# Graph layer: adjacency matmul, ReLU, residual add and layer norm

A Trainium2 kernel in raw Bass, and a series of changes to it. Each change is traced through the code, then its result is given.

The kernel first turns the item features and weights on the tensor engine and builds `h`, the 79 blocks of projected items, in SBUF. It then walks 19 tiles of 512 adjacency rows and one narrow tile of 288: the sync engine loads six column chunks per tile into three `raw` buffers, the vector engine transposes 32×32 squares into eight `adjT` slots, and the tensor engine accumulates 79 matmuls plus the user term into `acc[par]`. The scalar engine applies the ReLU with the user bias into `act_out`, takes the square root for the norm and issues the stores. The residual add and layer norm of one tile run on the vector engine between the transposes of the next tile, and those of the narrow tile after its own transposes. Counting semaphores order the engines against each other; `adjT_ready` and `adjT_used` each grow by 80 per tile.

## The reference

~~~python
import numpy as np
import jax
import jax.numpy as jnp
def _softmax(x, axis=-1):
    return jax.nn.softmax(x, axis=axis)
def _gelu(x):
    return jax.nn.gelu(x, approximate=True)
def _silu(x):
    return jax.nn.silu(x)
def _sigmoid(x):
    return jax.nn.sigmoid(x)
def _layernorm(x, axis=-1, eps=1e-05):
    m = jnp.mean(x, axis=axis, keepdims=True)
    v = jnp.var(x, axis=axis, keepdims=True)
    return (x - m) / jnp.sqrt(v + eps)
def _scatter_add(tgt, idx, src, axis=0):
    return tgt.at[idx].add(src)
def _segment_sum(src, seg, n):
    return jax.ops.segment_sum(src, seg, n)
kernel_name = 'mk_adj_resnorm_d1_adj_r2_f43521'
def setup_inputs(seed: int=0):
    np.random.seed(seed)
    _w = jnp.asarray
    def _rec_inputs():
        import jax
        import jax.numpy as jnp
        _gk = jax.random.key(seed)
        x = -8.776e-05 + 1 * jax.random.normal(jax.random.fold_in(_gk, 1), (10000, 128), jnp.float32)
        _w = (1.0 + jnp.arange(10000, dtype=jnp.float32)) ** (-0.5)
        _w = _w / _w.mean()
        _pij = jnp.clip(0.0008 * _w[:, None] * _w[None, :], 0.0, 1.0)
        _a = jax.random.uniform(jax.random.fold_in(_gk, 2), (10000, 10000)) < _pij
        _a = jnp.logical_or(_a, jnp.eye(10000, dtype=bool))
        _af = _a.astype(jnp.float32)
        _af = _af * jax.random.uniform(jax.random.fold_in(_gk, 3), (10000, 10000), jnp.float32, 0.05, 1)
        adj = _af
        return (x, adj)
    x, adj = _rec_inputs()
    def _L0_gnn_setup():
        import jax, jax.numpy as jnp
        import numpy as np
        N_USER = 10000
        N_ITEM = 10000
        HID = 128
        key = jax.random.key(seed)
        k1, k2, k3, k4, k5, k6, k7 = jax.random.split(key, 7)
        scale = 1.0 / np.sqrt(HID)
        return {'user_feat': jax.random.normal(k1, (N_USER, HID), dtype=jnp.float32), 'item_feat': jax.random.normal(k2, (N_ITEM, HID), dtype=jnp.float32), 'adj': jax.random.uniform(k3, (N_USER, N_ITEM), dtype=jnp.float32), 'W_item': jax.random.uniform(k4, (HID, HID), dtype=jnp.float32, minval=-scale, maxval=scale), 'b_item': jax.random.uniform(k5, (HID,), dtype=jnp.float32, minval=-scale, maxval=scale), 'W_user': jax.random.uniform(k6, (HID, HID), dtype=jnp.float32, minval=-scale, maxval=scale), 'b_user': jax.random.uniform(k7, (HID,), dtype=jnp.float32, minval=-scale, maxval=scale)}
    _L0_gnn_all = _L0_gnn_setup()
    _L0_gnn_in = {k: v for k, v in _L0_gnn_all.items() if k in ('item_feat', 'W_item', 'b_item', 'W_user', 'b_user')}
    del _L0_gnn_all
    return {'x': x, 'adj': adj, 'L0_gnn_item_feat': _L0_gnn_in['item_feat'], 'L0_gnn_W_item': _L0_gnn_in['W_item'], 'L0_gnn_b_item': _L0_gnn_in['b_item'], 'L0_gnn_W_user': _L0_gnn_in['W_user'], 'L0_gnn_b_user': _L0_gnn_in['b_user']}
def reference(x, adj, L0_gnn_item_feat, L0_gnn_W_item, L0_gnn_b_item, L0_gnn_W_user, L0_gnn_b_user):
    import jax
    import jax.numpy as jnp
    def _L0_gnn_ref(user_feat, item_feat, adj, W_item, b_item, W_user, b_user):
        import jax, jax.numpy as jnp
        import numpy as np
        N_USER = 10000
        N_ITEM = 10000
        HID = 128
        h = item_feat @ W_item.T + b_item
        b = user_feat @ W_user.T + b_user
        return jax.nn.relu(adj @ h + b)
    x = _layernorm(x + _L0_gnn_ref(x, L0_gnn_item_feat, adj, L0_gnn_W_item, L0_gnn_b_item, L0_gnn_W_user, L0_gnn_b_user), axis=-1)
    return x
_drawn_inputs = setup_inputs
def setup_inputs(seed=0):
    import zlib
    import numpy as np
    out = dict(_drawn_inputs(seed))
    spreads = {}
    factors = {}
    for name, (base, spread) in spreads.items():
        noise = np.random.default_rng([zlib.crc32(name.encode()), seed]).standard_normal(out[name].shape)
        drawn = base * np.exp(spread * noise) if base else spread * noise
        out[name] = jnp.asarray(drawn.astype(out[name].dtype))
    for name, factor in factors.items():
        out[name] = (out[name] * factor).astype(out[name].dtype)
    return out
~~~

## The kernel

This version passes the check below.

~~~python
from contextlib import ExitStack
import concourse.bass as bass
from concourse import mybir
FP32 = mybir.dt.float32
ALU = mybir.AluOpType
ACT = mybir.ActivationFunctionType
P = 128
SQ = 32
QUADS = P // SQ
N = 10000
D = 128
EPS = 1e-5
CHUNKS = 6
CB = 13
SEG = CB * SQ
REST = N - CHUNKS * CB * P
LAST_SEG = SEG + REST // QUADS
PAD_SEG = SEG + SQ
BLOCKS = CHUNKS * CB + 1
ROWS = 512
SETS = ROWS // SQ
FULL = N // ROWS
NARROW = -(-(N - FULL * ROWS) // SQ) * SQ
NARROW_AT = N - NARROW
DOUBLE = FULL * ROWS - NARROW_AT
TILES = FULL + 1
PAIRS = (FULL - 1) // 2
RAW = 3
SLOTS = 8
TURNS = -(-BLOCKS // SLOTS) * SLOTS
G = 4
GROUPS = -(-BLOCKS // G)
PE_TURN_OUT = 8
PE_TURN_X = 40
PE_ADD_X = 48
PE_SKEW = PE_TURN_OUT + 1
V_RESIDUAL, V_STATS, V_VAR, V_RSTD, V_NORM = 22, 24, 26, 32, 34
V_SKEW = V_NORM + 1
def chunk_of(k):
    return min(k // CB, CHUNKS - 1)
def seg_of(c):
    return LAST_SEG if c == CHUNKS - 1 else SEG
def col_of(c, a):
    return c * SEG * QUADS + a * seg_of(c)
def segments(rows):
    return [(q, min(P, rows - q * P)) for q in range(-(-rows // P))]
def build(nc, x, adj, item, w_item, b_item, w_user, b_user, out):
    ctx = ExitStack()
    with ctx:
        def sb(name, shape):
            return ctx.enter_context(nc.sbuf_tensor(name, shape, FP32))
        def ps(name, shape):
            return ctx.enter_context(nc.psum_tensor(name, shape, FP32))
        def sem(name):
            return ctx.enter_context(nc.semaphore(name))
        h = sb("h", [P, BLOCKS, D])
        raw = [sb(f"raw{i}", [P, SETS, PAD_SEG]) for i in range(RAW)]
        adjT = sb("adjT", [P, SLOTS, ROWS])
        ident = sb("ident", [P, P])
        w_raw = sb("w_raw", [P, 2, D])
        w_itemT = sb("w_itemT", [P, D])
        w_userT = sb("w_userT", [P, D])
        b_item_row = sb("b_item_row", [P, D])
        b_user_col = sb("b_user_col", [P, 1])
        eps_col = sb("eps_col", [P, 1])
        itemT = sb("itemT", [P, 2, G, P])
        x_nat = sb("x_nat", [P, 2, ROWS // P, D])
        xT = sb("xT", [P, ROWS])
        act_out = sb("act_out", [P, ROWS])
        y = sb("y", [P, ROWS // P, D])
        stats = sb("stats", [P, ROWS // P, 6])
        mv = sb("mv", [P, ROWS // P, 2])
        std = sb("std", [P, ROWS // P])
        rstd = sb("rstd", [P, ROWS // P])
        o = sb("o", [P, 2, ROWS // P, D])
        acc = [ps(f"acc{i}", [P, ROWS]) for i in range(2)]
        ps_t = [ps(f"ps_t{i}", [P, G, P]) for i in range(2)]
        ps_h = [ps(f"ps_h{i}", [P, G, D]) for i in range(2)]
        ps_x = ps("ps_x", [P, ROWS])
        ps_o = ps("ps_o", [P, ROWS // P, D])
        ident_zero = sem("ident_zero")
        ident_ready = sem("ident_ready")
        w_loaded = sem("w_loaded")
        bias_loaded = sem("bias_loaded")
        item_pad = sem("item_pad")
        item_loaded = [sem(f"item_loaded{c}") for c in range(CHUNKS)]
        item_rest_loaded = sem("item_rest_loaded")
        w_turned = sem("w_turned")
        w_ready = sem("w_ready")
        item_turned = sem("item_turned")
        itemT_ready = sem("itemT_ready")
        h_summed = sem("h_summed")
        h_ready = sem("h_ready")
        consts_set = sem("consts_set")
        pad_zeroed = sem("pad_zeroed")
        raw_loaded = [sem(f"raw_loaded{i}") for i in range(RAW)]
        adjT_ready = sem("adjT_ready")
        adjT_used = sem("adjT_used")
        x_loaded = [sem(f"x_loaded{i}") for i in range(2)]
        x_turned = sem("x_turned")
        xT_ready = sem("xT_ready")
        x_done = sem("x_done")
        relu_done = sem("relu_done")
        out_turned = sem("out_turned")
        y_ready = sem("y_ready")
        stats_ready = sem("stats_ready")
        var_ready = sem("var_ready")
        std_ready = sem("std_ready")
        rstd_ready = sem("rstd_ready")
        o_ready = sem("o_ready")
        out_stored = [sem(f"out_stored{i}") for i in range(2)]
        block = ctx.enter_context(nc.Block())
        def wait(eng, s, count):
            if not isinstance(count, int) or count > 0:
                eng.wait_ge(s, count)
        @block.sync
        def _(sp):
            def load_chunk(t, row0, rows, c):
                if c >= RAW:
                    wait(sp, adjT_ready, TURNS * t + CB * (c - RAW + 1))
                else:
                    wait(sp, adjT_ready, TURNS * (t - 1) + (TURNS if c + RAW == CHUNKS - 1 else CB * (c + RAW + 1)))
                for a in range(QUADS):
                    src = adj[bass.ds(row0, rows), col_of(c, a):col_of(c, a) + seg_of(c)]
                    sp.dma_start(raw[c % RAW][SQ * a:SQ * a + SQ, 0:rows // SQ, 0:seg_of(c)],
                                 src.rearrange("(r i) c -> i r c", i=SQ)).then_inc(raw_loaded[c % RAW], 16)
            def load_x(t, par, row0):
                wait(sp, y_ready, t - 1)
                sp.dma_start(x_nat[:, par, :, :],
                             x[bass.ds(row0, ROWS), :].rearrange("(q p) d -> p q d", p=P)
                             ).then_inc(x_loaded[par], 16)
            sp.dma_start(w_raw[:, 0, :], w_item).then_inc(w_loaded, 16)
            sp.dma_start(w_raw[:, 1, :], w_user).then_inc(w_loaded, 16)
            for c in range(CHUNKS):
                for a in range(QUADS):
                    rows = item[col_of(c, a):col_of(c, a) + SEG, :].rearrange("(b j) d -> j b d", j=SQ)
                    sp.dma_start(h[SQ * a:SQ * a + SQ, CB * c:CB * c + CB, :], rows).then_inc(item_loaded[c], 16)
                if c == 0:
                    sp.dma_start(b_item_row[:, :], b_item.rearrange("(o d) -> o d", o=1).to_broadcast([P, D])
                                 ).then_inc(bias_loaded, 16)
                    sp.dma_start(b_user_col[:, :], b_user.rearrange("(d o) -> d o", o=1)).then_inc(bias_loaded, 16)
            sp.wait_ge(item_pad, 1)
            for a in range(QUADS):
                first = col_of(CHUNKS - 1, a) + SEG
                sp.dma_start(h[SQ * a:SQ * a + REST // QUADS, BLOCKS - 1, :],
                             item[first:first + REST // QUADS, :]).then_inc(item_rest_loaded, 16)
            sp.wait_ge(pad_zeroed, 1)
            for c in range(RAW):
                load_chunk(0, 0, ROWS, c)
            load_x(0, 0, 0)
            with sp.Fori(0, PAIRS) as i:
                for par in range(2):
                    t = 2 * i + par
                    for c in range(RAW, CHUNKS):
                        load_chunk(t, ROWS * t, ROWS, c)
                    for c in range(RAW):
                        load_chunk(t + 1, ROWS * t + ROWS, ROWS, c)
                    load_x(t + 1, 1 - par, ROWS * t + ROWS)
            for c in range(RAW, CHUNKS):
                load_chunk(FULL - 1, ROWS * (FULL - 1), ROWS, c)
            for c in range(RAW):
                load_chunk(FULL, NARROW_AT, NARROW, c)
            wait(sp, y_ready, FULL - 1)
            for q, rows in segments(NARROW):
                sp.dma_start(x_nat[0:rows, FULL % 2, q, :],
                             x[NARROW_AT + P * q:NARROW_AT + P * q + rows, :]).then_inc(x_loaded[FULL % 2], 16)
            for c in range(RAW, CHUNKS):
                load_chunk(FULL, NARROW_AT, NARROW, c)
        @block.gpsimd
        def _(pool):
            nc.gpsimd.memset(ident[:, :], 0.0).then_inc(ident_zero, 1)
            pool.wait_ge(ident_zero, 1)
            nc.gpsimd.affine_select(out=ident[:, :], in_=ident[:, :], compare_op=ALU.not_equal, fill=1.0,
                                    base=0, pattern=[[-1, P]], channel_multiplier=1).then_inc(ident_ready, 1)
        @block.tensor
        def _(pe):
            def blocks(i, par, k0, k1, rows=ROWS, last_out=True):
                t = 2 * i + par
                for k in range(k0, k1):
                    if k == 0:
                        wait(pe, relu_done, t - 1)
                    pe.wait_ge(adjT_ready, TURNS * t + k + 1)
                    nc.tensor.matmul(acc[par][:, 0:rows], h[:, k, :], adjT[:, k % SLOTS, 0:rows],
                                     start=(k == 0), stop=(k == BLOCKS - 1)
                                     ).then_inc(adjT_used, TURNS - k if k == BLOCKS - 1 else 1)
                    if k == PE_TURN_OUT and last_out:
                        turn_out(t - 1, ROWS)
                    if k == PE_TURN_X:
                        pe.wait_ge(x_loaded[par], 16 * i + 16 * (1 if rows == ROWS else len(segments(rows))))
                        wait(pe, xT_ready, t)
                        for q, n in segments(rows):
                            last = nc.tensor.transpose(ps_x[:, P * q:P * q + n], x_nat[0:n, par, q, :],
                                                       ident[0:n, 0:n])
                        last.then_inc(x_turned, 1)
                    if k == PE_ADD_X:
                        pe.wait_ge(xT_ready, t + 1)
                        nc.tensor.matmul(acc[par][:, 0:rows], w_userT[:, :], xT[:, 0:rows],
                                         start=False, stop=False).then_inc(x_done, 1)
            def turn_out(t, rows):
                pe.wait_ge(relu_done, t + 1)
                wait(pe, y_ready, t)
                for q, n in segments(rows):
                    last = nc.tensor.transpose(ps_o[0:n, q, :], act_out[:, P * q:P * q + n], ident[:, :])
                last.then_inc(out_turned, 1)
            pe.wait_ge(ident_ready, 1)
            pe.wait_ge(w_loaded, 32)
            for n in range(2):
                nc.tensor.transpose(ps_t[1][:, n, :], w_raw[:, n, :], ident[:, :]).then_inc(w_turned, 1)
            def turn_items(g):
                pe.wait_ge(item_loaded[chunk_of(min(G * g + G, BLOCKS) - 1)], 16 * QUADS)
                if G * g + G >= BLOCKS:
                    pe.wait_ge(item_rest_loaded, 16 * QUADS)
                wait(pe, itemT_ready, g - 1)
                for j, k in enumerate(range(G * g, min(G * g + G, BLOCKS))):
                    last = nc.tensor.transpose(ps_t[g % 2][:, j, :], h[:, k, :], ident[:, :])
                last.then_inc(item_turned, 1)
            turn_items(0)
            pe.wait_ge(w_ready, 1)
            for g in range(GROUPS):
                if g + 1 < GROUPS:
                    turn_items(g + 1)
                pe.wait_ge(itemT_ready, g + 1)
                wait(pe, h_ready, g - 1)
                for j, k in enumerate(range(G * g, min(G * g + G, BLOCKS))):
                    last = nc.tensor.matmul(ps_h[g % 2][:, j, :], itemT[:, g % 2, j, :], w_itemT[:, :],
                                            start=True, stop=True)
                last.then_inc(h_summed, 1)
            pe.wait_ge(h_ready, GROUPS)
            blocks(0, 0, 0, PE_SKEW, last_out=False)
            with pe.Fori(0, PAIRS) as i:
                blocks(i, 0, PE_SKEW, BLOCKS)
                blocks(i, 1, 0, PE_SKEW)
                blocks(i, 1, PE_SKEW, BLOCKS)
                blocks(i + 1, 0, 0, PE_SKEW)
            blocks(PAIRS, 0, PE_SKEW, BLOCKS)
            blocks(PAIRS, 1, 0, BLOCKS, NARROW)
            turn_out(FULL, NARROW)
        @block.scalar
        def _(act):
            def move_xT(t, rows):
                wait(act, x_done, t)
                act.wait_ge(x_turned, t + 1)
                nc.scalar.copy(xT[:, 0:rows], ps_x[:, 0:rows]).then_inc(xT_ready, 1)
            def relu(t, par, rows):
                act.wait_ge(adjT_used, TURNS * t + TURNS)
                act.wait_ge(x_done, t + 1)
                wait(act, out_turned, t)
                nc.scalar.activation(act_out[:, 0:rows], acc[par][:, 0:rows], ACT.Relu,
                                     bias=b_user_col[:, 0:1]).then_inc(relu_done, 1)
            def root(t):
                act.wait_ge(var_ready, t + 1)
                wait(act, rstd_ready, t)
                nc.scalar.activation(std[:, :], mv[:, :, 1], ACT.Sqrt, bias=eps_col[:, 0:1]
                                     ).then_inc(std_ready, 1)
            def store(t, par, row0):
                act.wait_ge(o_ready, t + 1)
                act.dma_start(out[bass.ds(row0, ROWS), :].rearrange("(q p) d -> p q d", p=P),
                              o[:, par, :, :]).then_inc(out_stored[par], 16)
            act.wait_ge(w_turned, 2)
            nc.scalar.copy(w_itemT[:, :], ps_t[1][:, 0, :])
            nc.scalar.copy(w_userT[:, :], ps_t[1][:, 1, :]).then_inc(w_ready, 1)
            for g in range(GROUPS):
                n = min(G, BLOCKS - G * g)
                act.wait_ge(item_turned, g + 1)
                wait(act, h_summed, g - 1)
                nc.scalar.copy(itemT[:, g % 2, 0:n, :], ps_t[g % 2][:, 0:n, :]).then_inc(itemT_ready, 1)
            act.wait_ge(bias_loaded, 32)
            act.wait_ge(consts_set, 1)
            move_xT(0, ROWS)
            with act.Fori(0, PAIRS) as i:
                for par in range(2):
                    t = 2 * i + par
                    relu(t, par, ROWS)
                    root(t)
                    store(t, par, ROWS * t)
                    move_xT(t + 1, ROWS)
            relu(FULL - 1, 0, ROWS)
            root(FULL - 1)
            store(FULL - 1, 0, ROWS * (FULL - 1))
            move_xT(FULL, NARROW)
            relu(FULL, 1, NARROW)
            root(FULL)
            act.wait_ge(o_ready, FULL + 1)
            for q, n in segments(NARROW):
                lo = DOUBLE if q == 0 else 0
                act.dma_start(out[NARROW_AT + P * q + lo:NARROW_AT + P * q + n, :], o[lo:n, 1, q, :]
                              ).then_inc(out_stored[1], 16)
            act.wait_ge(out_stored[0], 16 * (PAIRS + 1))
            act.wait_ge(out_stored[1], 16 * PAIRS + 16 * len(segments(NARROW)))
        @block.vector
        def _(dve):
            def blocks(i, par, k0, k1, rows=ROWS, last_out=True):
                t = 2 * i + par
                for k in range(k0, k1):
                    c = chunk_of(k)
                    if k == CB * c:
                        fills = CHUNKS // RAW * t + c // RAW + 1
                        dve.wait_ge(raw_loaded[c % RAW], 16 * QUADS * fills)
                    wait(dve, adjT_used, TURNS * t + k - SLOTS + 1)
                    if k == V_VAR and last_out:
                        dve.wait_ge(stats_ready, t)
                    b = k - CB * c
                    turned = nc.vector.transpose(
                        adjT[:, k % SLOTS, 0:rows].rearrange("p (r i) -> p r i", i=SQ),
                        raw[c % RAW][:, 0:rows // SQ, SQ * b:SQ * b + SQ])
                    turned.then_inc(adjT_ready, TURNS - k if k == BLOCKS - 1 else 1)
                    if last_out:
                        finish(k, i if par == 1 else i - 1, 1 - par, ROWS)
            def finish(k, i, par, rows):
                t = 2 * i + par
                if k == V_RESIDUAL:
                    dve.wait_ge(out_turned, t + 1)
                    for q, n in segments(rows):
                        last = nc.vector.tensor_tensor(y[0:n, q, :], ps_o[0:n, q, :], x_nat[0:n, par, q, :], ALU.add)
                    last.then_inc(y_ready, 1)
                if k == V_STATS:
                    dve.wait_ge(y_ready, t + 1)
                    for q, n in segments(rows):
                        last = nc.vector.bn_stats(stats[0:n, q, :], y[0:n, q, :])
                    last.then_inc(stats_ready, 1)
                if k == V_VAR:
                    if isinstance(t, int):
                        dve.wait_ge(stats_ready, t + 1)
                    for q, n in segments(rows):
                        last = nc.vector.bn_aggr(mv[0:n, q, :], stats[0:n, q, :])
                    last.then_inc(var_ready, 1)
                if k == V_RSTD:
                    dve.wait_ge(std_ready, t + 1)
                    nc.vector.reciprocal(rstd[:, :], std[:, :]).then_inc(rstd_ready, 1)
                if k == V_NORM:
                    dve.wait_ge(rstd_ready, t + 1)
                    wait(dve, out_stored[par], 16 * i)
                    for q, n in segments(rows):
                        last = nc.vector.tensor_scalar(o[0:n, par, q, :], y[0:n, q, :], mv[0:n, q, 0:1],
                                                       rstd[0:n, q:q + 1], ALU.subtract, ALU.mult)
                    last.then_inc(o_ready, 1)
            nc.vector.memset(h[:, BLOCKS - 1, :], 0.0).then_inc(item_pad, 1)
            nc.vector.memset(raw[(CHUNKS - 1) % RAW][:, :, SEG:PAD_SEG], 0.0).then_inc(pad_zeroed, 1)
            nc.vector.memset(eps_col[:, :], EPS).then_inc(consts_set, 1)
            dve.wait_ge(bias_loaded, 32)
            for g in range(GROUPS):
                n = min(G, BLOCKS - G * g)
                dve.wait_ge(h_summed, g + 1)
                nc.vector.tensor_tensor(h[:, G * g:G * g + n, :], ps_h[g % 2][:, 0:n, :],
                                        b_item_row[:, :].rearrange("p (o d) -> p o d", o=1).to_broadcast([P, n, D]),
                                        ALU.add).then_inc(h_ready, 1)
            blocks(0, 0, 0, V_SKEW, last_out=False)
            with dve.Fori(0, PAIRS) as i:
                blocks(i, 0, V_SKEW, BLOCKS)
                blocks(i, 1, 0, V_SKEW)
                blocks(i, 1, V_SKEW, BLOCKS)
                blocks(i + 1, 0, 0, V_SKEW)
            blocks(PAIRS, 0, V_SKEW, BLOCKS)
            blocks(PAIRS, 1, 0, BLOCKS, NARROW)
            for k in (V_RESIDUAL, V_STATS, V_VAR, V_RSTD, V_NORM):
                finish(k, PAIRS, 1, NARROW)
_INS = ["x", "adj", "L0_gnn_item_feat", "L0_gnn_W_item", "L0_gnn_b_item", "L0_gnn_W_user", "L0_gnn_b_user"]
def kernel(**inputs):
    import numpy as _np
    import concourse.bacc as _bacc
    from concourse import mybir as _mybir
    from concourse.bass_utils import run_bass_kernel_spmd as _run
    nc = _bacc.Bacc("TRN2", target_bir_lowering=False, num_devices=1)
    arrays, args = {}, []
    for name in _INS:
        a = _np.ascontiguousarray(inputs[name])
        arrays[f"in_{name}_dram"] = a
        args.append(nc.dram_tensor(f"in_{name}_dram", a.shape, _mybir.dt.from_np(a.dtype), kind="ExternalInput").ap())
    args.append(nc.dram_tensor("out_0_dram", (N, D), _mybir.dt.float32, kind="ExternalOutput").ap())
    build(nc, *args)
    return _run(nc, [arrays], core_ids=[0]).results[0]["out_0_dram"]
~~~

## The check

Each version is built for the chip and then run in the instruction-level simulator with its race detector on. The run must end, and the outputs must be finite and agree with the reference within bounds. A version can fail by a data race (a PSUM bank conflict among them), a semaphore race, a deadlock, NaN or inf, wrong values, a read of memory that it has not written, or a refusal by the build. The simulator fills memory that was never written with NaN and refuses most reads of bytes that still belong to an earlier tile.

## Change 1, to the kernel above

~~~diff
--- before.py
+++ after.py
@@ -274,6 +274,7 @@
                     root(t)
                     store(t, par, ROWS * t)
                     move_xT(t + 1, ROWS)
+                    act.wait_ge(out_stored[par], 16 * i + 16)
             relu(FULL - 1, 0, ROWS)
             root(FULL - 1)
             store(FULL - 1, 0, ROWS * (FULL - 1))
@@ -329,7 +330,6 @@
                     nc.vector.reciprocal(rstd[:, :], std[:, :]).then_inc(rstd_ready, 1)
                 if k == V_NORM:
                     dve.wait_ge(rstd_ready, t + 1)
-                    wait(dve, out_stored[par], 16 * i)
                     for q, n in segments(rows):
                         last = nc.vector.tensor_scalar(o[0:n, par, q, :], y[0:n, q, :], mv[0:n, q, 0:1],
                                                        rstd[0:n, q:q + 1], ALU.subtract, ALU.mult)
~~~

The change takes the wait on `out_stored[par]` out of the vector engine's `V_NORM` step and places one on the scalar engine after `move_xT(t + 1, ROWS)` in the loop. Two things are to be checked: whether every `tensor_scalar` that rewrites `o[par]` is ordered after the store that reads it, and whether the scalar engine's new wait can always be met without work queued behind it.

`store(t, par, ...)` reads `o[:, par, :, :]`, and the next writer of that half is the `tensor_scalar` of tile `t + 2`. On the scalar engine `act.wait_ge(out_stored[par], 16 * i + 16)` now follows that store, and `root(t + 2)` comes later in the same stream. The vector engine's reciprocal for tile `t + 2` waits on `std_ready` >= `t + 3`, which that `root` raises, and `V_NORM` waits on the reciprocal through `rstd_ready`. The store has ended before the rewrite. Tiles 18 and 19 reuse the halves stored by tiles 16 and 17, whose waits at `i` = 8 ask for 144.

Each store adds 16 to its half's semaphore, so after the store of iteration `i` the total is 16·(`i` + 1), the count asked for. That store was issued earlier on the scalar engine, after `o_ready`, and the transfer needs nothing further from that engine. `move_xT(t + 1, ROWS)` also precedes the wait, so the tensor engine's `xT_ready` at `PE_ADD_X` is not held behind it.

Verdict: it passes the check.

Result: the version passed the check.

## Change 2, to the kernel above

~~~diff
--- before.py
+++ after.py
@@ -84,7 +84,6 @@
         bias_loaded = sem("bias_loaded")
         item_pad = sem("item_pad")
         item_loaded = [sem(f"item_loaded{c}") for c in range(CHUNKS)]
-        item_rest_loaded = sem("item_rest_loaded")
         w_turned = sem("w_turned")
         w_ready = sem("w_ready")
         item_turned = sem("item_turned")
@@ -143,7 +142,7 @@
             for a in range(QUADS):
                 first = col_of(CHUNKS - 1, a) + SEG
                 sp.dma_start(h[SQ * a:SQ * a + REST // QUADS, BLOCKS - 1, :],
-                             item[first:first + REST // QUADS, :]).then_inc(item_rest_loaded, 16)
+                             item[first:first + REST // QUADS, :]).then_inc(item_loaded[CHUNKS - 1], 16)
             sp.wait_ge(pad_zeroed, 1)
             for c in range(RAW):
                 load_chunk(0, 0, ROWS, c)
@@ -207,9 +206,8 @@
             for n in range(2):
                 nc.tensor.transpose(ps_t[1][:, n, :], w_raw[:, n, :], ident[:, :]).then_inc(w_turned, 1)
             def turn_items(g):
-                pe.wait_ge(item_loaded[chunk_of(min(G * g + G, BLOCKS) - 1)], 16 * QUADS)
-                if G * g + G >= BLOCKS:
-                    pe.wait_ge(item_rest_loaded, 16 * QUADS)
+                pe.wait_ge(item_loaded[chunk_of(min(G * g + G, BLOCKS) - 1)],
+                           64 if G * g + G <= BLOCKS - 1 else 128)
                 wait(pe, itemT_ready, g - 1)
                 for j, k in enumerate(range(G * g, min(G * g + G, BLOCKS))):
                     last = nc.tensor.transpose(ps_t[g % 2][:, j, :], h[:, k, :], ident[:, :])
~~~

The change drops `item_rest_loaded`, lets the four remainder loads increment `item_loaded[CHUNKS - 1]`, and has `turn_items` wait for 64 or 128. Two things are to be checked: whether a count of 64 on `item_loaded[CHUNKS - 1]` means the last chunk's four main loads have landed, and whether the group holding block `BLOCKS - 1` waits for all eight loads.

The main loads of chunk 5 are four `dma_start` calls that add 16 each to `item_loaded[5]`, 64 in all. The four remainder loads now add 16 each to the same semaphore, for a total of 128. Between the two sets the sync engine waits only at `sp.wait_ge(item_pad, 1)`, which a vector memset satisfies, so all eight transfers can be in flight together. Groups 16, 17 and 18 end at blocks 67, 71 and 75, in chunk 5, and wait for 64.

The Trainium skill (DMA: Bandwidth & Descriptors) states that a transfer issued from SP uses `k` engines, with `k` dividing the slowest dimension, and that the sequencer writes the other 16 − `k` increments at once. A remainder load covers 4 partitions, so `k` is at most 4, and four such loads supply 48 before any data lands. Partial increments of the main loads fill the rest of 64, and the transposes of `h[:, k, :]` can read blocks that have not arrived.

Group 19 contains block 78 and waits for 128, which needs all eight loads. The ambiguous wait is the 64 at group 16, earlier on the tensor engine.

Verdict: it fails with a semaphore race.

Result: the version failed with a semaphore race.

~~~text
SemaphoreRace: PE (I-660) waits for semaphore $110 item_loaded5 >= 64, which can be met by SP (I-76) (incremented it to 16), SP (I-77) (incremented it to 32), SP (I-78) (incremented it to 48), SP (I-79) (incremented it to 64) and also by SP (I-81) (incremented it to 80), SP (I-82) (incremented it to 96), SP (I-83) (incremented it to 112), SP (I-84) (incremented it to 128): on hardware the wait may pass after either.
~~~

## Change 3, on top of change 1

~~~diff
--- before.py
+++ after.py
@@ -125,7 +125,6 @@
                     sp.dma_start(raw[c % RAW][SQ * a:SQ * a + SQ, 0:rows // SQ, 0:seg_of(c)],
                                  src.rearrange("(r i) c -> i r c", i=SQ)).then_inc(raw_loaded[c % RAW], 16)
             def load_x(t, par, row0):
-                wait(sp, y_ready, t - 1)
                 sp.dma_start(x_nat[:, par, :, :],
                              x[bass.ds(row0, ROWS), :].rearrange("(q p) d -> p q d", p=P)
                              ).then_inc(x_loaded[par], 16)
@@ -160,7 +159,6 @@
                 load_chunk(FULL - 1, ROWS * (FULL - 1), ROWS, c)
             for c in range(RAW):
                 load_chunk(FULL, NARROW_AT, NARROW, c)
-            wait(sp, y_ready, FULL - 1)
             for q, rows in segments(NARROW):
                 sp.dma_start(x_nat[0:rows, FULL % 2, q, :],
                              x[NARROW_AT + P * q:NARROW_AT + P * q + rows, :]).then_inc(x_loaded[FULL % 2], 16)
@@ -177,8 +175,6 @@
             def blocks(i, par, k0, k1, rows=ROWS, last_out=True):
                 t = 2 * i + par
                 for k in range(k0, k1):
-                    if k == 0:
-                        wait(pe, relu_done, t - 1)
                     pe.wait_ge(adjT_ready, TURNS * t + k + 1)
                     nc.tensor.matmul(acc[par][:, 0:rows], h[:, k, :], adjT[:, k % SLOTS, 0:rows],
                                      start=(k == 0), stop=(k == BLOCKS - 1)
@@ -187,7 +183,6 @@
                         turn_out(t - 1, ROWS)
                     if k == PE_TURN_X:
                         pe.wait_ge(x_loaded[par], 16 * i + 16 * (1 if rows == ROWS else len(segments(rows))))
-                        wait(pe, xT_ready, t)
                         for q, n in segments(rows):
                             last = nc.tensor.transpose(ps_x[:, P * q:P * q + n], x_nat[0:n, par, q, :],
                                                        ident[0:n, 0:n])
@@ -238,18 +233,15 @@
         @block.scalar
         def _(act):
             def move_xT(t, rows):
-                wait(act, x_done, t)
                 act.wait_ge(x_turned, t + 1)
                 nc.scalar.copy(xT[:, 0:rows], ps_x[:, 0:rows]).then_inc(xT_ready, 1)
             def relu(t, par, rows):
                 act.wait_ge(adjT_used, TURNS * t + TURNS)
                 act.wait_ge(x_done, t + 1)
-                wait(act, out_turned, t)
                 nc.scalar.activation(act_out[:, 0:rows], acc[par][:, 0:rows], ACT.Relu,
                                      bias=b_user_col[:, 0:1]).then_inc(relu_done, 1)
             def root(t):
                 act.wait_ge(var_ready, t + 1)
-                wait(act, rstd_ready, t)
                 nc.scalar.activation(std[:, :], mv[:, :, 1], ACT.Sqrt, bias=eps_col[:, 0:1]
                                      ).then_inc(std_ready, 1)
             def store(t, par, row0):
~~~

The change removes waits on `y_ready`, `relu_done`, `xT_ready`, `x_done`, `out_turned` and `rstd_ready` that preceded the reuse of a buffer. Two things are to be checked: whether the waits left before each load into `x_nat` order it after the residual add that reads that half, and whether the `k == 0` matmul into `acc[par]` still follows the `relu` that reads it.

`load_x(t + 1, ...)` refills the `x_nat` half that tile `t - 1` used. Ahead of it on the sync engine, `load_chunk` for `c` = 2 of tile `t + 1` waits for `adjT_ready` >= 80·(`t` + 1), reached by block 78 of tile `t`. The vector engine issues that block behind its `V_STATS` wait for `y_ready` >= `t`, which the residual add of tile `t - 1` raises. The narrow load follows a wait for 1520, behind `y_ready` >= 18, so tile 17's add is over.

The `k == 0` matmul of tile `t` overwrites what `relu(t - 2)` reads. At `k` = 8 of tile `t - 1` the tensor engine runs `turn_out(t - 2, ...)`, whose `relu_done` wait is for `t - 1`, so the read has ended.

`ps_x` is covered by the `xT_ready` wait at `PE_ADD_X` of the tile before, and `xT` by the `x_done` wait in `relu(t - 1)`. For `act_out`, `root(t - 1)` waits on `var_ready`, downstream of `out_turned`. For `std`, `store(t - 1)` waits on `o_ready`, downstream of `rstd_ready`.

Verdict: it passes the check.

Result: the version passed the check.

## Change 4, to the kernel above

~~~diff
--- before.py
+++ after.py
@@ -198,7 +198,6 @@
                                          start=False, stop=False).then_inc(x_done, 1)
             def turn_out(t, rows):
                 pe.wait_ge(relu_done, t + 1)
-                wait(pe, y_ready, t)
                 for q, n in segments(rows):
                     last = nc.tensor.transpose(ps_o[0:n, q, :], act_out[:, P * q:P * q + n], ident[:, :])
                 last.then_inc(out_turned, 1)
~~~

The change removes the wait on `y_ready` from `turn_out`, leaving `relu_done` as the only wait in that function. Two things are to be checked: whether the residual add has finished reading `ps_o` for one tile before the next tile's transposes overwrite it, and whether the same ordering holds for the final `turn_out(FULL, NARROW)` outside the loop.

`turn_out(t, ...)` writes `ps_o`, last read by the residual add of tile `t - 1` at `V_RESIDUAL` = 22, while the vector engine works on tile `t`. Two steps later, at `V_STATS` = 24, that engine waits for `y_ready` >= `t`, which the add raises. In `blocks`, inside the loop and for the narrow tile, `turn_out(t, ...)` stands behind the `k` = 8 matmul of tile `t + 1`, and that matmul waits for `adjT_ready` >= 80·(`t` + 1) + 9. The vector engine supplies this count from block 8 of tile `t + 1`, issued behind the `y_ready` wait. The add has therefore read `ps_o` before the transposes start, and tile 0 has no earlier reader.

The closing `turn_out(FULL, NARROW)` follows all 79 matmuls of tile 19. The last of them waited for `adjT_ready` >= 80·19 + 79 = 1599. Tile 18's add runs at step 22 of tile 19, and the wait for `y_ready` >= 19 stands at step 24, ahead of block 78, which takes the count past 1599. The same ordering covers the narrow tile.

Verdict: it passes the check.

Result: the version passed the check.

## Change 5, to the kernel above

~~~diff
--- before.py
+++ after.py
@@ -125,7 +125,6 @@
                     sp.dma_start(raw[c % RAW][SQ * a:SQ * a + SQ, 0:rows // SQ, 0:seg_of(c)],
                                  src.rearrange("(r i) c -> i r c", i=SQ)).then_inc(raw_loaded[c % RAW], 16)
             def load_x(t, par, row0):
-                wait(sp, y_ready, t - 1)
                 sp.dma_start(x_nat[:, par, :, :],
                              x[bass.ds(row0, ROWS), :].rearrange("(q p) d -> p q d", p=P)
                              ).then_inc(x_loaded[par], 16)
@@ -160,7 +159,6 @@
                 load_chunk(FULL - 1, ROWS * (FULL - 1), ROWS, c)
             for c in range(RAW):
                 load_chunk(FULL, NARROW_AT, NARROW, c)
-            wait(sp, y_ready, FULL - 1)
             for q, rows in segments(NARROW):
                 sp.dma_start(x_nat[0:rows, FULL % 2, q, :],
                              x[NARROW_AT + P * q:NARROW_AT + P * q + rows, :]).then_inc(x_loaded[FULL % 2], 16)
@@ -187,7 +185,6 @@
                         turn_out(t - 1, ROWS)
                     if k == PE_TURN_X:
                         pe.wait_ge(x_loaded[par], 16 * i + 16 * (1 if rows == ROWS else len(segments(rows))))
-                        wait(pe, xT_ready, t)
                         for q, n in segments(rows):
                             last = nc.tensor.transpose(ps_x[:, P * q:P * q + n], x_nat[0:n, par, q, :],
                                                        ident[0:n, 0:n])
@@ -244,12 +241,10 @@
             def relu(t, par, rows):
                 act.wait_ge(adjT_used, TURNS * t + TURNS)
                 act.wait_ge(x_done, t + 1)
-                wait(act, out_turned, t)
                 nc.scalar.activation(act_out[:, 0:rows], acc[par][:, 0:rows], ACT.Relu,
                                      bias=b_user_col[:, 0:1]).then_inc(relu_done, 1)
             def root(t):
                 act.wait_ge(var_ready, t + 1)
-                wait(act, rstd_ready, t)
                 nc.scalar.activation(std[:, :], mv[:, :, 1], ACT.Sqrt, bias=eps_col[:, 0:1]
                                      ).then_inc(std_ready, 1)
             def store(t, par, row0):
~~~

The change removes the `y_ready` waits before loads into `x_nat`, the `xT_ready` wait before the transposes into `ps_x`, and the `out_turned` and `rstd_ready` waits in `relu` and `root`. Two things are to be checked: whether `act_out` and `std` have been read before `relu` and `root` rewrite them, and whether each `x_nat` half has been read before it is refilled.

`relu(t)` rewrites `act_out`, which `turn_out(t - 1, ...)` reads. Ahead of it on the scalar engine, `root(t - 1)` waits for `var_ready` >= `t`. The vector engine raises that from `bn_aggr`, behind waits on `stats_ready`, on `y_ready` and, at `V_RESIDUAL`, on `out_turned` >= `t`, so the transposes have finished reading. `root(t)` rewrites `std`, which the reciprocal of tile `t - 1` reads. `store(t - 1, ...)` precedes it and waits for `o_ready` >= `t`, raised at `V_NORM` behind `dve.wait_ge(rstd_ready, t + 1)` for that same tile.

`load_x(t + 1, ...)` refills the half of tile `t - 1`. The `load_chunk` for `c` = 2 before it waits for `adjT_ready` >= 80·(`t` + 1), from block 78 of tile `t`. That block is behind the `V_STATS` wait for `y_ready` >= `t`, so tile `t - 1`'s add is done; the narrow load gets the same from its wait for 1520.

For `ps_x`, the tensor engine waits at `PE_ADD_X` of tile `t - 1` for `xT_ready` >= `t`, before step 40 of tile `t`.

Verdict: it passes the check.

Result: the version passed the check.
